# A change to a kernel

A Trainium2 kernel in raw Bass. Each change is traced through the code before it is run; then its result is given, and at the end why.

## The reference

~~~python
import numpy as np
import jax
import jax.numpy as jnp
def _softmax(x, axis=-1):
    return jax.nn.softmax(x, axis=axis)
def _gelu(x):
    return jax.nn.gelu(x, approximate=True)
def _silu(x):
    return jax.nn.silu(x)
def _sigmoid(x):
    return jax.nn.sigmoid(x)
def _layernorm(x, axis=-1, eps=1e-05):
    m = jnp.mean(x, axis=axis, keepdims=True)
    v = jnp.var(x, axis=axis, keepdims=True)
    return (x - m) / jnp.sqrt(v + eps)
def _scatter_add(tgt, idx, src, axis=0):
    return tgt.at[idx].add(src)
def _segment_sum(src, seg, n):
    return jax.ops.segment_sum(src, seg, n)
kernel_name = 'mk_adj_resnorm_d1_adj_r2_c253b2'
def setup_inputs(seed: int=0):
    np.random.seed(seed)
    _w = jnp.asarray
    def _rec_inputs():
        import jax
        import jax.numpy as jnp
        _gk = jax.random.key(seed)
        x = -0.0005207 + 1.001 * jax.random.normal(jax.random.fold_in(_gk, 1), (8192, 128), jnp.float32)
        _w = (1.0 + jnp.arange(8192, dtype=jnp.float32)) ** (-0.5)
        _w = _w / _w.mean()
        _pij = jnp.clip(0.00195312 * _w[:, None] * _w[None, :], 0.0, 1.0)
        _a = jax.random.uniform(jax.random.fold_in(_gk, 2), (8192, 8192)) < _pij
        adj = _a.astype(jnp.int32)
        return (x, adj)
    x, adj = _rec_inputs()
    def _L0_gnn_setup():
        import jax, jax.numpy as jnp
        import numpy as np
        ALPHA = 0.2
        MASK_VAL = -9000000000000000.0
        key = jax.random.key(seed)
        k1, k2, k3, k4 = jax.random.split(key, 4)
        N, Fin, Fout = (4096, 128, 128)
        h = jax.random.normal(k1, (N, Fin), dtype=jnp.float32)
        adj = jax.random.randint(k2, (N, N), 0, 2, dtype=jnp.int32)
        W = jax.random.normal(k3, (Fin, Fout), dtype=jnp.float32) * 0.06
        a = jax.random.normal(k4, (2 * Fout, 1), dtype=jnp.float32) * 0.06
        return {'h': h, 'adj': adj, 'W': W, 'a': a}
    _L0_gnn_all = _L0_gnn_setup()
    _L0_gnn_in = {k: v for k, v in _L0_gnn_all.items() if k in ('W', 'a')}
    del _L0_gnn_all
    return {'x': x, 'adj': adj, 'L0_gnn_W': _L0_gnn_in['W'], 'L0_gnn_a': _L0_gnn_in['a']}
def reference(x, adj, L0_gnn_W, L0_gnn_a):
    import jax
    import jax.numpy as jnp
    def _L0_gnn_ref(h, adj, W, a):
        import jax, jax.numpy as jnp
        import numpy as np
        ALPHA = 0.2
        MASK_VAL = -9000000000000000.0
        Fout = W.shape[1]
        Wh = h @ W
        a1, a2 = (a[:Fout, 0], a[Fout:, 0])
        e = (Wh @ a1)[:, None] + (Wh @ a2)[None, :]
        e = jnp.where(e > 0, e, ALPHA * e)
        e = jnp.where(adj > 0, e, MASK_VAL)
        attention = jax.nn.softmax(e, axis=1)
        h_prime = attention @ Wh
        return jax.nn.elu(h_prime)
    x = _layernorm(x + _L0_gnn_ref(x, adj, L0_gnn_W, L0_gnn_a), axis=-1)
    return x
_drawn_inputs = setup_inputs
def setup_inputs(seed=0):
    import zlib
    import numpy as np
    out = dict(_drawn_inputs(seed))
    spreads = {}
    factors = {}
    for name, (base, spread) in spreads.items():
        noise = np.random.default_rng([zlib.crc32(name.encode()), seed]).standard_normal(out[name].shape)
        drawn = base * np.exp(spread * noise) if base else spread * noise
        out[name] = jnp.asarray(drawn.astype(out[name].dtype))
    for name, factor in factors.items():
        out[name] = (out[name] * factor).astype(out[name].dtype)
    return out
~~~

## The kernel

This version passes the check below. Parts that the changes do not touch are left out, as marked.

~~~python
from contextlib import ExitStack
import concourse.bass as bass
from concourse import mybir
ALU = mybir.AluOpType
ACT = mybir.ActivationFunctionType
F32 = mybir.dt.float32
F16 = mybir.dt.float16
I32 = mybir.dt.int32
AX = mybir.AxisListType
RMAX = bass.bass_isa.ReduceOp.max
P = 128
LEAK = 0.2
LN_EPS = 1e-5
TINY = 1e-30
V_TOP = 16384.0
MASKED = -9e15
NARROW = 8.0
EDGE_GAIN = 100.0
def gat_kernel(nc, x, adj, W, a, out):
    N, D = x.shape
    assert D == P and N % 512 == 0
    RB = 4
    GROUP = RB * P
    NG = N // GROUP
    NC = N // P
    UC = 2
    UNITS = NC // UC
    SC = 4
    SLABS = NC // SC
    SU = SC // UC
    RING = 4
    UB = 4
    EB = UB // SU
    C1 = D + 1
    CW = D + 2
    XR = 4
    VQ = NC // SC
    SLAB = SC * GROUP
    with ExitStack() as ctx:
        def sb(name, shape, dt):
            return ctx.enter_context(nc.sbuf_tensor(name, shape, dt))
        def ps(name, shape, dt):
            return ctx.enter_context(nc.psum_tensor(name, shape, dt))
        def sem(name):
            return ctx.enter_context(nc.semaphore(name))
# ... lines 46 to 49 left out
        V = values[:, :].rearrange("p (c k w) -> p c k w", k=4, w=C1)
        s_row = sb("s_row", [P, N], F32)
        neg_t = sb("neg_t", [P, NC], F32)
        alpha = sb("alpha", [P, NC], F32)
        beta = sb("beta", [P, NC], F32)
        ident = sb("ident", [P, P], F32)
        edge_bias = sb("edge_bias", [P, 1], F32)
        wh_max = sb("wh_max", [P, 1], F32)
        mean_wh = sb("mean_wh", [P, D], F32)
        shared = sb("shared", [P, NC * CW], F32)
        wh = shared[:, :].rearrange("p (c w) -> p c w", w=CW)
# ... lines 61 to 63 left out
        UW = UC * GROUP
# ... lines 65 to 76 left out
        w_in = sb("w_in", [P, CW], F32)
        w_t = sb("w_t", [P, D], F32)
        a_in = sb("a_in", [P, 2], F32)
        ones = sb("ones", [P, P], F32)
        wa1 = sb("wa1", [P, P], F32)
        x_edge = sb("x_edge", [P, XR * GROUP], F32)
        x_nat = [x_edge[:, k * GROUP:(k + 1) * GROUP].rearrange("p (r d) -> p r d", r=RB) for k in range(XR)]
        assert EB * SLAB <= 2 * XR * GROUP
        edge = [x_edge[:, :].bitcast(F16)[:, k * SLAB:(k + 1) * SLAB] for k in range(EB)]
        x_t = [sb(f"x_t{k}", [P, GROUP], F32) for k in range(2)]
        q1 = sb("q1", [P, NC], F32)
        q2 = sb("q2", [P, NC], F32)
        z08 = sb("z08", [P, NC], F32)
        zmin = sb("zmin", [P, NC], F32)
        zmax = sb("zmax", [P, NC], F32)
        stat = sb("stat", [P, 16], F32)
        T_MAX, WH_MAX, T_MIN_NEG, T_NEG, T_NEG_LEAK, WH_INV, TO_TOP, TO_MEAN, RANGE, NARROW_F = (
            slice(k, k + 1) for k in range(3, 13))
        gmax = sb("gmax", [P, NG], F32)
        ident_h = sb("ident_h", [P, P], F16)
        x_res = sb("x_res", [P, RB, D], F32)
        mix = sb("mix", [P, RB, C1], F32)
        scratch = sb("scratch", [P, 2 * 2 * SC * C1], F32)
        v_full = [scratch[:, b * 2 * SC * C1:(b + 1) * 2 * SC * C1].rearrange("p (k c w) -> p k c w", k=2, w=C1)
                  for b in range(2)]
        assert RB * (C1 + 3 * D) <= 4 * SC * C1
        low_part = scratch[:, 0:RB * C1].rearrange("p (r w) -> p r w", w=C1)
        h, hneg, hpos = (scratch[:, RB * C1 + k * GROUP:RB * C1 + (k + 1) * GROUP].rearrange("p (r d) -> p r d", d=D)
                         for k in range(3))
        empty = sb("empty", [P, RB], F32)
        den = sb("den", [P, RB], F32)
        rden = sb("rden", [P, RB], F32)
        rscale = sb("rscale", [P, RB], F32)
        fill = sb("fill", [P, RB, D], F32)
        bn = sb("bn", [P, RB, 6], F32)
        mv = sb("mv", [P, RB, 2], F32)
        numbers = sb("numbers", [P, 4], F32)
        veps = sb("veps", [P, RB], F32)
        rstd = sb("rstd", [P, RB], F32)
        y_out = sb("y_out", [P, RB, D], F32)
        psT = [ps(f"psT{k}", [P, SLAB], F16) for k in range(2)]
        acc = [ps(f"acc{r}", [P, 512], F32) for r in range(RB)]
        p_xt = [psT[k][:, 0:2 * GROUP].bitcast(F32) for k in range(2)]
        p_srow = [psT[k][:, 2 * GROUP:4 * GROUP].bitcast(F32) for k in range(2)]
        p_wh = [[acc[2 * k][:, 0:2 * CW], acc[2 * k + 1][:, 0:2 * CW]] for k in range(2)]
        w_in_landed = sem("w_in_landed")
        x_landed = [sem(f"x_landed{k}") for k in range(XR)]
        slab_landed = [sem(f"slab_landed{k}") for k in range(RING)]
        x_res_landed = sem("x_res_landed")
        out_stored = sem("out_stored")
        consts_ready = sem("consts_ready")
        wt_ready = sem("wt_ready")
        wt_copied = sem("wt_copied")
# ... lines 130 to 132 left out
        wh_ready = sem("wh_ready")
        wh_dve = sem("wh_dve")
        wh_act = sem("wh_act")
        srow_copied = sem("srow_copied")
        gmax_ready = sem("gmax_ready")
        dve_step = sem("dve_step")
        pmax_in = sem("pmax_in")
        pmax_out = sem("pmax_out")
        bias_ready = sem("bias_ready")
        z_ready = sem("z_ready")
        q_ready = sem("q_ready")
        qs_ready = sem("qs_ready")
        full1_ready = sem("full1_ready")
        full2_ready = sem("full2_ready")
        high_ready = sem("high_ready")
        low_parts = sem("low_parts")
        mask_ready = sem("mask_ready")
# ... lines 150 to 166 left out
        inverse_ready = sem("inverse_ready")
        h_ready = sem("h_ready")
        elu_parts = sem("elu_parts")
        res_ready = sem("res_ready")
        bn_done = sem("bn_done")
        mv_ready = sem("mv_ready")
        y_ready = sem("y_ready")
        pool_step = sem("pool_step")
        adj_rows = adj.rearrange("(r p) m -> p r m", p=P)
        x_rows = x.rearrange("(r p) d -> p r d", p=P)
        out_rows = out.rearrange("(r p) d -> p r d", p=P)
        def path_of(eng):
            eng.wait_ge(narrow_ready, 1)
            return eng.value_load(narrow[0:1, 0:1], min_val=0, max_val=1)
        block = ctx.enter_context(nc.Block())
        @block.sync
        def _(sp):
            sp.dma_start(w_in[:, 0:D], W).then_inc(w_in_landed, 16)
            def load_x(b, k, first):
                if not first:
                    sp.wait_ge(xt_ready, b * XR + k - XR + 1)
# ... lines 188 to 214 left out
                with sp.Fori(1, NC) as i:
                    sp.wait_ge(scores_ready, i)
                    sp.dma_start(adj_row, adj_rows[:, bass.ds(i, 1), :]).then_inc(row_landed, 16)
            sp.wait_ge(out_stored, 16 * NG)
        @block.gpsimd
        def _(pool):
            nc.gpsimd.memset(ones[:, :], 1.0).then_inc(pool_step, 1)
# ... lines 222 to 231 left out
            pool.wait_ge(pmax_in, 3)
            nc.gpsimd.partition_all_reduce(stat[:, 3:6], stat[:, 0:3], P, RMAX).then_inc(pmax_out, 1)
            pool.wait_ge(qs_ready, 2)
            def full_values(o, i, first):
                if not first:
                    pool.wait_ge(low_parts, o + i - 1)
                    pool.wait_ge(high_ready, o + i - 1)
                cs = bass.ds((o + i) * SC, SC)
                nc.gpsimd.tensor_tensor(v_full[i][:, 1], wh[:, cs, 0:C1],
                                        q2[:, cs].unsqueeze(2).broadcast_to([P, SC, C1]), ALU.mult
                                        ).then_inc(full2_ready, 1)
            for i in range(2):
                full_values(0, i, True)
            with pool.Fori(1, VQ // 2) as o:
                for i in range(2):
                    full_values(2 * o, i, False)
            def rows(m):
                return m.unsqueeze(2).broadcast_to([P, RB, D])
            def number(k, shape):
                ap = numbers[:, k:k + 1]
                return ap.unsqueeze(2).broadcast_to(shape) if len(shape) == 3 else ap.broadcast_to(shape)
            tt = nc.gpsimd.tensor_tensor
            full, few = [P, RB, D], [P, RB]
            STEPS = 7
# ... lines 256 to 278 left out
                tt(y_out[:, :, :], y_out[:, :, :], rows(rstd[:, :]), ALU.mult).then_inc(y_ready, 1)
                assert n[0] == STEPS, n[0]
            epilogue(0)
            with pool.Fori(1, NG) as g:
                epilogue(g)
        @block.scalar
        def _(act):
            act.dma_start(a_in[:, :], a.rearrange("(k p) o -> p (k o)", p=P),
                          allow_slow_non_contiguous=True).then_inc(w_in_landed, 16)
            def turn_x(g, k):
                act.wait_ge(xt_ready, g + 1)
                if not (type(g) is int and g < 2):
                    act.wait_ge(wh_ready, g - 1)
                nc.scalar.copy(x_t[k][:, :], p_xt[k]).then_inc(xt_copied, 1)
            def keep(g, k):
                act.wait_ge(wh_ready, g + 1)
                nc.scalar.copy(s_row[:, bass.ds(g * GROUP, GROUP)], p_srow[k]).then_inc(srow_copied, 1)
                nc.scalar.copy(wh[:, bass.ds(g * RB + 2, 2), :],
                               p_wh[k][1].rearrange("p (c w) -> p c w", w=CW)).then_inc(wh_act, 1)
            turn_x(0, 0)
            turn_x(1, 1)
            keep(0, 0)
            with act.Fori(1, NG // 2) as b:
                for k in range(2):
                    turn_x(2 * b + k, k)
                    keep(2 * b + k - 1, 1 - k)
            keep(NG - 1, 1)
            act.wait_ge(bias_ready, 2)
            nc.scalar.activation(q1[:, :], neg_t[:, :], ACT.Exp, bias=stat[:, T_NEG], scale=-1.0).then_inc(q_ready, 1)
            nc.scalar.activation(q2[:, :], neg_t[:, :], ACT.Exp, bias=stat[:, T_NEG_LEAK], scale=-LEAK).then_inc(q_ready, 1)
            act.wait_ge(z_ready, 1)
            nc.scalar.activation(alpha[:, :], zmin[:, :], ACT.Exp).then_inc(q_ready, 1)
            nc.scalar.activation(beta[:, :], zmax[:, :], ACT.Exp, scale=-1.0).then_inc(q_ready, 1)
            def edges(k, landed, n, first):
                act.wait_ge(slab_landed[k], 16 * landed)
                if not first:
                    act.wait_ge(psT_ready, n - 1)
                nc.scalar.activation(mask[k % 2][:, :, :], slab[k][:, :, :], ACT.Tanh,
                                     bias=edge_bias[:, 0:1], scale=EDGE_GAIN).then_inc(mask_ready, 1)
            def high_values(o):
                for i in range(2):
                    act.wait_ge(full1_ready, 2 * o + i + 1)
                    act.wait_ge(full2_ready, 2 * o + i + 1)
                    nc.scalar.copy(V[:, bass.ds((2 * o + i) * SC, SC), 0:4:2, :],
                                   v_full[i].rearrange("p k c w -> p c k w")).then_inc(high_ready, 1)
            def turned(n, k, first):
                act.wait_ge(psT_ready, n + 1)
                if not first:
                    act.wait_ge(neg_ready, SU * (n - EB + 1))
                nc.scalar.copy(edge[k % EB], psT[k % 2][:, :]).then_inc(edge_ready, 1)
            high_values(0)
            edges(0, 1, 0, True)
            with act.Fori(1, 3) as o:
                high_values(o)
            edges(1, 1, 1, True)
            with act.Fori(3, 5) as o:
                high_values(o)
            turned(0, 0, True)
            high_values(5)
            turned(1, 1, True)
            high_values(6)
            edges(2, 1, 2, False)
            high_values(7)
            edges(3, 1, 3, False)
            assert VQ == 16
            def evacuate(g):
                act.wait_ge(unit_used, UNITS * g + UNITS)
                for r in range(RB):
                    nc.scalar.activation(low_part[:, r, :], acc[r][:, C1:2 * C1], ACT.Copy,
                                         scale=beta[:, bass.ds(g * RB + r, 1)]).then_inc(low_ready, 1)
            def elu(g):
                act.wait_ge(h_ready, g + 1)
                nc.scalar.activation(hpos[:, :, :], h[:, :, :], ACT.Relu).then_inc(elu_parts, 1)
                nc.scalar.activation(hneg[:, :, :], h[:, :, :], ACT.Relu, scale=-1.0).then_inc(elu_parts, 1)
                act.wait_ge(elu_parts, 3 * g + 2)
                nc.scalar.activation(hneg[:, :, :], hneg[:, :, :], ACT.Exp, scale=-1.0).then_inc(elu_parts, 1)
            def store(g):
                act.wait_ge(y_ready, g + 1)
                act.dma_start(out_rows[:, bass.ds(g * RB, RB), :], y_out[:, :, :]).then_inc(out_stored, 16)
            def load_res(g):
                if type(g) is not int or g > 0:
                    act.wait_ge(res_ready, g)
                act.dma_start(x_res[:, :, :], x_rows[:, bass.ds(g * RB, RB), :]).then_inc(x_res_landed, 16)
            def group(g, first):
                for m in range(RING if first else 0, SLABS):
                    n = g * SLABS + m
                    turned(n - 2, m, False)
                    if m == 3 and not first:
                        evacuate(g - 1)
                    if True:
                        edges(m % RING, g * (SLABS // RING) + m // RING + 1, n, False)
                    if m == 3 and not first:
                        load_res(g - 1)
                    if m == 7 and not first:
                        elu(g - 1)
                    if m == 14 and not first:
                        store(g - 1)
            def general_rows(i):
                act.wait_ge(scores_ready, i + 1)
                nc.scalar.activation(score, score, ACT.Exp, bias=neg_max[:, 0:1]).then_inc(probs_ready, 1)
            def general_group(g):
                load_res(g)
                for r in range(RB):
                    general_rows(g * RB + r)
                elu(g)
                store(g)
            with act.If(path_of(act) == 1):
                group(0, True)
                with act.Fori(1, NG) as g:
                    group(g, False)
                for k in range(2):
                    turned(NG * SLABS - 2 + k, k, False)
                evacuate(NG - 1)
                load_res(NG - 1)
                elu(NG - 1)
                store(NG - 1)
            with act.Else():
                general_group(0)
                with act.Fori(1, NG) as g:
                    general_group(g)
        @block.vector
        def _(dve):
            chained = [0]
            def link(ins):
                ins.then_inc(dve_step, 1)
                chained[0] += 1
                dve.wait_ge(dve_step, chained[0])
            dve.wait_ge(wt_ready, 1)
            nc.vector.tensor_copy(w_t[:, :], p_xt[0][:, 0:D]).then_inc(wt_copied, 1)
            dve.wait_ge(wt_ready, 2)
            dve.wait_ge(consts_ready, 4)
            link(nc.vector.tensor_copy(w_in[:, D:D + 1], p_srow[0][:, 1:2]))
            link(nc.vector.tensor_copy(w_in[:, D + 1:CW], p_srow[0][:, 0:1]))
            nc.vector.tensor_scalar(wa1[:, :], ones[:, :], w_in[:, D + 1:CW], None, ALU.mult).then_inc(wt_copied, 1)
            def keep_wh(g, k):
                dve.wait_ge(wh_ready, g + 1)
                nc.vector.tensor_copy(wh[:, bass.ds(g * RB, 2), :],
                                      p_wh[k][0].rearrange("p (c w) -> p c w", w=CW)).then_inc(wh_dve, 1)
            def largest_wh(g):
                dve.wait_ge(wh_dve, g + 1)
                dve.wait_ge(wh_act, g + 1)
# ... lines 420 to 441 left out
            dve.wait_ge(q_ready, 2)
            nc.vector.tensor_scalar(q1[:, :], q1[:, :], stat[:, TO_TOP], None, ALU.mult).then_inc(qs_ready, 1)
            nc.vector.tensor_scalar(q2[:, :], q2[:, :], stat[:, TO_TOP], None, ALU.mult).then_inc(qs_ready, 1)
            link(nc.vector.tensor_tensor(stat[:, RANGE], stat[:, T_MAX], stat[:, T_MIN_NEG], ALU.add))
            link(nc.vector.tensor_scalar(stat[:, NARROW_F], stat[:, RANGE], NARROW, None, ALU.is_le))
            nc.vector.tensor_copy(narrow[:, :], stat[:, NARROW_F]).then_inc(narrow_ready, 1)
            link(nc.vector.tensor_scalar(z08[:, :], wh[:, :, D + 1], stat[:, T_MAX], 1.0 - LEAK, ALU.add, ALU.mult))
            link(nc.vector.tensor_scalar(zmin[:, :], z08[:, :], 0.0, None, ALU.min))
            nc.vector.tensor_scalar(zmax[:, :], z08[:, :], 0.0, None, ALU.max).then_inc(z_ready, 1)
            dve.wait_ge(qs_ready, 2)
            def full_values(o, i, first):
                if not first:
                    dve.wait_ge(low_parts, o + i - 1)
                    dve.wait_ge(high_ready, o + i - 1)
                cs = bass.ds((o + i) * SC, SC)
                nc.vector.tensor_tensor(v_full[i][:, 0], wh[:, cs, 0:C1],
                                        q1[:, cs].unsqueeze(2).broadcast_to([P, SC, C1]), ALU.mult
                                        ).then_inc(full1_ready, 1)
            def low_values(o, i):
                dve.wait_ge(high_ready, o + i + 1)
                vs = V[:, bass.ds((o + i) * SC, SC)]
                nc.vector.tensor_tensor(vs[:, :, 1:4:2, :], v_full[i].rearrange("p k c w -> p c k w"),
                                        vs[:, :, 0:4:2, :], ALU.subtract).then_inc(low_parts, 1)
            full_values(0, 0, True)
            full_values(0, 1, True)
            with dve.Fori(0, VQ // 2 - 1) as o:
                for i in range(2):
                    low_values(2 * o, i)
                    full_values(2 * o + 2, i, False)
            for i in range(2):
                low_values(VQ - 2, i)
            nc.vector.tensor_scalar(stat[:, TO_MEAN], stat[:, WH_INV], 1.0 / N, None, ALU.mult).then_inc(dve_step, 1)
            chained[0] += 1
            dve.wait_ge(wt_ready, 3)
            dve.wait_ge(dve_step, chained[0])
            nc.vector.tensor_scalar(mean_wh[:, :], acc[3][:, 0:D], stat[:, TO_MEAN], None, ALU.mult).then_inc(mean_taken, 1)
            dve.wait_ge(low_parts, VQ)
            dve.wait_ge(full2_ready, VQ)
            dve.wait_ge(wt_ready, 3)
            dve.wait_ge(srow_copied, NG)
            def split(g, n, c0, u, first):
# ... lines 483 to 506 left out
            def statistics(g):
                dve.wait_ge(res_ready, g + 1)
                for r in range(RB):
                    nc.vector.bn_stats(bn[:, r, :], h[:, r, :]).then_inc(bn_done, 1)
            def aggregate():
                for r in range(RB):
                    ins = nc.vector.bn_aggr(mv[:, r, :], bn[:, r, :])
                ins.then_inc(mv_ready, 1)
# ... lines 515 to 548 left out
                dve.wait_ge(score_step, step + 3)
                nc.vector.tensor_reduce(neg_max[:, :], score, AX.X, ALU.max, negate=True).then_inc(scores_ready, 1)
                general_turns(i + 1, False, lambda q: nc.vector.tensor_copy(x_t[0][:, :], p_xt[0]))
            def general_group(g):
                for r in range(RB):
                    i = g * RB + r
                    general_rows(i)
                    dve.wait_ge(sums_ready, i + 1)
                    nc.vector.tensor_copy(mix[:, r, :], acc[0][:, 0:C1]).then_inc(mix_ready, 1)
                invert(g)
                statistics(g)
                dve.wait_ge(bn_done, RB * g + RB)
                nc.vector.tensor_copy(row_max[:, :], neg_max[:, :])
                aggregate()
            with dve.If(path_of(dve) == 1):
                group(0, True)
                with dve.Fori(1, NG) as g:
                    group(g, False)
                combine(NG - 1)
                invert(NG - 1)
                statistics(NG - 1)
                dve.wait_ge(bn_done, RB * NG)
                aggregate()
            with dve.Else():
                nc.vector.memset(wh[:, :, D], 1.0).then_inc(ones_col, 1)
                nc.vector.memset(wh_max[:, :], 1.0).then_inc(ones_col, 1)
                general_turns(0, True, lambda q: nc.vector.tensor_scalar(
                    t_row[:, bass.ds(q * GROUP, GROUP)], p_xt[0], -1.0, None, ALU.mult))
                dve.wait_ge(turn_copied, NC // RB)
                general_group(0)
                with dve.Fori(1, NG) as g:
                    general_group(g)
        @block.tensor
        def _(pe):
            mm = nc.tensor.matmul
            pe.wait_ge(w_in_landed, 32)
            pe.wait_ge(consts_ready, 4)
            nc.tensor.transpose(p_xt[0][:, 0:D], w_in[:, 0:D], ident[:, :]).then_inc(wt_ready, 1)
            pe.wait_ge(wt_copied, 1)
            mm(p_srow[0][:, 0:2], w_t[:, :], a_in[:, :], start=True, stop=True).then_inc(wt_ready, 1)
            pe.wait_ge(wt_copied, 2)
            def turn_x(b, i):
                g, k = b * XR + i, i % 2
                pe.wait_ge(x_landed[i], 16 * (b + 1))
                if not (type(g) is int and g < 2):
                    pe.wait_ge(xt_copied, g - 1)
                for r in range(RB):
                    ins = nc.tensor.transpose(p_xt[k][:, r * P:(r + 1) * P], x_nat[i][:, r, :], ident[:, :])
                ins.then_inc(xt_ready, 1)
            def project_x(g, k):
                pe.wait_ge(xt_copied, g + 1)
                if not (type(g) is int and g < 2):
                    pe.wait_ge(wh_dve, g - 1)
                    pe.wait_ge(wh_act, g - 1)
                    pe.wait_ge(srow_copied, g - 1)
                mm(p_srow[k], wa1[:, :], x_t[k][:, :], start=True, stop=True)
                for r in range(RB):
                    ins = mm(p_wh[k][r // 2][:, (r % 2) * CW:(r % 2 + 1) * CW], x_t[k][:, r * P:(r + 1) * P],
                             w_in[:, :], start=True, stop=True)
                ins.then_inc(wh_ready, 1)
            for i in range(XR):
                turn_x(0, i)
                if i:
                    project_x(i - 1, (i - 1) % 2)
            with pe.Fori(1, NG // XR) as b:
                for i in range(XR):
                    turn_x(b, i)
                    project_x(b * XR + i - 1, (i - 1) % 2)
            project_x(NG - 1, 1)
            pe.wait_ge(wh_dve, NG)
            pe.wait_ge(wh_act, NG)
            for c in range(NC):
                ins = mm(acc[3][:, 0:D], ones[:, :], wh[:, c, 0:D], start=(c == 0), stop=(c == NC - 1))
# ... lines 622 to 665 left out
            QUADS = NC // RB
# ... lines 667 to 716 left out
_INS = ["x", "adj", "L0_gnn_W", "L0_gnn_a"]
def kernel(**inputs):
# ... lines 719 to 724 left out
    for name in _INS:
        a = _np.ascontiguousarray(inputs[name])
        arrays[f"in_{name}_dram"] = a
        args.append(nc.dram_tensor(f"in_{name}_dram", a.shape, _mybir.dt.from_np(a.dtype), kind="ExternalInput").ap())
    shape = inputs["x"].shape
    args.append(nc.dram_tensor("out_0_dram", shape, _mybir.dt.float32, kind="ExternalOutput").ap())
# ... lines 731 to 734 left out
~~~

## The check

Each version is built for the chip and then run in the instruction-level simulator with its race detector on. The run must end, and the outputs must be finite and agree with the reference within bounds. A version can fail by a data race, a semaphore race, a deadlock, NaN or inf, wrong values, a read of memory that it has not written, or a refusal by the build. The simulator fills memory that was never written with NaN and refuses most reads of bytes that still belong to an earlier tile.

## Change 1, to the kernel above

~~~diff
--- before.py
+++ after.py
@@ -35,6 +35,7 @@
     CW = D + 2
     XR = 4
     VQ = NC // SC
+    VB = 4
     SLAB = SC * GROUP
     with ExitStack() as ctx:
         def sb(name, shape, dt):
@@ -78,7 +79,7 @@
         w_t = sb("w_t", [P, D], F32)
         a_in = sb("a_in", [P, 2], F32)
         ones = sb("ones", [P, P], F32)
-        wa1 = sb("wa1", [P, P], F32)
+        s_cols = [sb(f"s_cols{k}", [P, RB], F32) for k in range(2)]
         x_edge = sb("x_edge", [P, XR * GROUP], F32)
         x_nat = [x_edge[:, k * GROUP:(k + 1) * GROUP].rearrange("p (r d) -> p r d", r=RB) for k in range(XR)]
         assert EB * SLAB <= 2 * XR * GROUP
@@ -94,26 +95,24 @@
             slice(k, k + 1) for k in range(3, 13))
         gmax = sb("gmax", [P, NG], F32)
         ident_h = sb("ident_h", [P, P], F16)
-        x_res = sb("x_res", [P, RB, D], F32)
-        mix = sb("mix", [P, RB, C1], F32)
-        scratch = sb("scratch", [P, 2 * 2 * SC * C1], F32)
+        scratch = sb("scratch", [P, VB * 2 * SC * C1], F32)
         v_full = [scratch[:, b * 2 * SC * C1:(b + 1) * 2 * SC * C1].rearrange("p (k c w) -> p k c w", k=2, w=C1)
-                  for b in range(2)]
-        assert RB * (C1 + 3 * D) <= 4 * SC * C1
-        low_part = scratch[:, 0:RB * C1].rearrange("p (r w) -> p r w", w=C1)
-        h, hneg, hpos = (scratch[:, RB * C1 + k * GROUP:RB * C1 + (k + 1) * GROUP].rearrange("p (r d) -> p r d", d=D)
-                         for k in range(3))
+                  for b in range(VB)]
+        assert 2 * RB * C1 + 6 * GROUP <= VB * 2 * SC * C1
+        low_part, mix = (scratch[:, k * RB * C1:(k + 1) * RB * C1].rearrange("p (r w) -> p r w", w=C1)
+                         for k in range(2))
+        wide = scratch[:, 2 * RB * C1:]
+        x_res, fill, h, hneg, hpos, y_out = (
+            wide[:, k * GROUP:(k + 1) * GROUP].rearrange("p (r d) -> p r d", d=D) for k in range(6))
         empty = sb("empty", [P, RB], F32)
         den = sb("den", [P, RB], F32)
         rden = sb("rden", [P, RB], F32)
         rscale = sb("rscale", [P, RB], F32)
-        fill = sb("fill", [P, RB, D], F32)
         bn = sb("bn", [P, RB, 6], F32)
         mv = sb("mv", [P, RB, 2], F32)
         numbers = sb("numbers", [P, 4], F32)
         veps = sb("veps", [P, RB], F32)
         rstd = sb("rstd", [P, RB], F32)
-        y_out = sb("y_out", [P, RB, D], F32)
         psT = [ps(f"psT{k}", [P, SLAB], F16) for k in range(2)]
         acc = [ps(f"acc{r}", [P, 512], F32) for r in range(RB)]
         p_xt = [psT[k][:, 0:2 * GROUP].bitcast(F32) for k in range(2)]
@@ -133,6 +132,9 @@
         wh_ready = sem("wh_ready")
         wh_dve = sem("wh_dve")
         wh_act = sem("wh_act")
+        s_cols_dve = sem("s_cols_dve")
+        s_cols_act = sem("s_cols_act")
+        srow_ready = sem("srow_ready")
         srow_copied = sem("srow_copied")
         gmax_ready = sem("gmax_ready")
         dve_step = sem("dve_step")
@@ -142,8 +144,8 @@
         z_ready = sem("z_ready")
         q_ready = sem("q_ready")
         qs_ready = sem("qs_ready")
-        full1_ready = sem("full1_ready")
-        full2_ready = sem("full2_ready")
+        full_dve = sem("full_dve")
+        full_pool = sem("full_pool")
         high_ready = sem("high_ready")
         low_parts = sem("low_parts")
         mask_ready = sem("mask_ready")
@@ -169,6 +171,8 @@
         elu_parts = sem("elu_parts")
         res_ready = sem("res_ready")
         bn_done = sem("bn_done")
+        rstd_ready = sem("rstd_ready")
+        last_step = sem("last_step")
         mv_ready = sem("mv_ready")
         y_ready = sem("y_ready")
         pool_step = sem("pool_step")
@@ -181,7 +185,6 @@
         block = ctx.enter_context(nc.Block())
         @block.sync
         def _(sp):
-            sp.dma_start(w_in[:, 0:D], W).then_inc(w_in_landed, 16)
             def load_x(b, k, first):
                 if not first:
                     sp.wait_ge(xt_ready, b * XR + k - XR + 1)
@@ -215,7 +218,7 @@
                 with sp.Fori(1, NC) as i:
                     sp.wait_ge(scores_ready, i)
                     sp.dma_start(adj_row, adj_rows[:, bass.ds(i, 1), :]).then_inc(row_landed, 16)
-            sp.wait_ge(out_stored, 16 * NG)
+            sp.wait_ge(out_stored, 16 * (NG + 1))
         @block.gpsimd
         def _(pool):
             nc.gpsimd.memset(ones[:, :], 1.0).then_inc(pool_step, 1)
@@ -232,19 +235,19 @@
             pool.wait_ge(pmax_in, 3)
             nc.gpsimd.partition_all_reduce(stat[:, 3:6], stat[:, 0:3], P, RMAX).then_inc(pmax_out, 1)
             pool.wait_ge(qs_ready, 2)
-            def full_values(o, i, first):
-                if not first:
-                    pool.wait_ge(low_parts, o + i - 1)
-                    pool.wait_ge(high_ready, o + i - 1)
-                cs = bass.ds((o + i) * SC, SC)
-                nc.gpsimd.tensor_tensor(v_full[i][:, 1], wh[:, cs, 0:C1],
-                                        q2[:, cs].unsqueeze(2).broadcast_to([P, SC, C1]), ALU.mult
-                                        ).then_inc(full2_ready, 1)
-            for i in range(2):
-                full_values(0, i, True)
-            with pool.Fori(1, VQ // 2) as o:
-                for i in range(2):
-                    full_values(2 * o, i, False)
+            def full_values(o, first):
+                for i in range(VB):
+                    if not first:
+                        pool.wait_ge(low_parts, VB * (o - 1) + i + 1)
+                        pool.wait_ge(high_ready, VB * (o - 1) + i + 1)
+                    cs = bass.ds((o * VB + i) * SC, SC)
+                    for k, q in ((1, q2), (0, q1)) if i == VB - 1 else ((1, q2),):
+                        nc.gpsimd.tensor_tensor(v_full[i][:, k], wh[:, cs, 0:C1],
+                                                q[:, cs].unsqueeze(2).broadcast_to([P, SC, C1]), ALU.mult
+                                                ).then_inc(full_pool, 1)
+            full_values(0, True)
+            with pool.Fori(1, VQ // VB) as o:
+                full_values(o, False)
             def rows(m):
                 return m.unsqueeze(2).broadcast_to([P, RB, D])
             def number(k, shape):
@@ -279,10 +282,15 @@
                 tt(y_out[:, :, :], y_out[:, :, :], rows(rstd[:, :]), ALU.mult).then_inc(y_ready, 1)
                 assert n[0] == STEPS, n[0]
             epilogue(0)
-            with pool.Fori(1, NG) as g:
+            with pool.Fori(1, NG - 1) as g:
                 epilogue(g)
+            pool.wait_ge(mv_ready, NG)
+            tt(veps[:, :], mv[:, :, 1], number(2, few), ALU.add).then_inc(pool_step, 1)
+            pool.wait_ge(pool_step, 2 + (NG - 1) * STEPS + 1)
+            tt(rstd[:, :], veps[:, :], number(3, few), ALU.pow).then_inc(rstd_ready, 1)
         @block.scalar
         def _(act):
+            act.dma_start(w_in[:, 0:D], W).then_inc(w_in_landed, 16)
             act.dma_start(a_in[:, :], a.rearrange("(k p) o -> p (k o)", p=P),
                           allow_slow_non_contiguous=True).then_inc(w_in_landed, 16)
             def turn_x(g, k):
@@ -290,57 +298,72 @@
                 if not (type(g) is int and g < 2):
                     act.wait_ge(wh_ready, g - 1)
                 nc.scalar.copy(x_t[k][:, :], p_xt[k]).then_inc(xt_copied, 1)
-            def keep(g, k):
+            def keep_wh(g, k):
                 act.wait_ge(wh_ready, g + 1)
+                if not (type(g) is int and g < 2):
+                    act.wait_ge(srow_ready, g - 1)
+                half = p_wh[k][1].rearrange("p (c w) -> p c w", w=CW)
+                nc.scalar.copy(s_cols[k][:, 2:4], half[:, :, D + 1]).then_inc(s_cols_act, 1)
+                nc.scalar.copy(wh[:, bass.ds(g * RB + 2, 2), :], half).then_inc(wh_act, 1)
+            def keep_s(g, k):
+                act.wait_ge(srow_ready, g + 1)
                 nc.scalar.copy(s_row[:, bass.ds(g * GROUP, GROUP)], p_srow[k]).then_inc(srow_copied, 1)
-                nc.scalar.copy(wh[:, bass.ds(g * RB + 2, 2), :],
-                               p_wh[k][1].rearrange("p (c w) -> p c w", w=CW)).then_inc(wh_act, 1)
             turn_x(0, 0)
             turn_x(1, 1)
-            keep(0, 0)
-            with act.Fori(1, NG // 2) as b:
+            keep_wh(0, 0)
+            for g in range(2, 4):
+                turn_x(g, g % 2)
+                keep_wh(g - 1, 1 - g % 2)
+                keep_s(g - 2, g % 2)
+            with act.Fori(2, NG // 2) as b:
                 for k in range(2):
                     turn_x(2 * b + k, k)
-                    keep(2 * b + k - 1, 1 - k)
-            keep(NG - 1, 1)
+                    keep_wh(2 * b + k - 1, 1 - k)
+                    keep_s(2 * b + k - 2, k)
+            keep_wh(NG - 1, 1)
+            keep_s(NG - 2, 0)
+            keep_s(NG - 1, 1)
             act.wait_ge(bias_ready, 2)
             nc.scalar.activation(q1[:, :], neg_t[:, :], ACT.Exp, bias=stat[:, T_NEG], scale=-1.0).then_inc(q_ready, 1)
             nc.scalar.activation(q2[:, :], neg_t[:, :], ACT.Exp, bias=stat[:, T_NEG_LEAK], scale=-LEAK).then_inc(q_ready, 1)
-            act.wait_ge(z_ready, 1)
-            nc.scalar.activation(alpha[:, :], zmin[:, :], ACT.Exp).then_inc(q_ready, 1)
-            nc.scalar.activation(beta[:, :], zmax[:, :], ACT.Exp, scale=-1.0).then_inc(q_ready, 1)
+            def factors():
+                act.wait_ge(z_ready, 1)
+                nc.scalar.activation(alpha[:, :], zmin[:, :], ACT.Exp).then_inc(q_ready, 1)
+                nc.scalar.activation(beta[:, :], zmax[:, :], ACT.Exp, scale=-1.0).then_inc(q_ready, 1)
             def edges(k, landed, n, first):
                 act.wait_ge(slab_landed[k], 16 * landed)
                 if not first:
                     act.wait_ge(psT_ready, n - 1)
                 nc.scalar.activation(mask[k % 2][:, :, :], slab[k][:, :, :], ACT.Tanh,
                                      bias=edge_bias[:, 0:1], scale=EDGE_GAIN).then_inc(mask_ready, 1)
-            def high_values(o):
-                for i in range(2):
-                    act.wait_ge(full1_ready, 2 * o + i + 1)
-                    act.wait_ge(full2_ready, 2 * o + i + 1)
-                    nc.scalar.copy(V[:, bass.ds((2 * o + i) * SC, SC), 0:4:2, :],
+            def high_values(o, some):
+                for i in some:
+                    act.wait_ge(full_dve, (VB - 1) * o + min(i + 1, VB - 1))
+                    act.wait_ge(full_pool, (VB + 1) * o + i + 1 + (i == VB - 1))
+                    nc.scalar.copy(V[:, bass.ds((VB * o + i) * SC, SC), 0:4:2, :],
                                    v_full[i].rearrange("p k c w -> p c k w")).then_inc(high_ready, 1)
             def turned(n, k, first):
                 act.wait_ge(psT_ready, n + 1)
                 if not first:
                     act.wait_ge(neg_ready, SU * (n - EB + 1))
                 nc.scalar.copy(edge[k % EB], psT[k % 2][:, :]).then_inc(edge_ready, 1)
-            high_values(0)
+            assert VQ // VB == 4 and EB == 2
+            early, late = (0, 1), (2, 3)
+            high_values(0, early)
+            factors()
             edges(0, 1, 0, True)
-            with act.Fori(1, 3) as o:
-                high_values(o)
+            high_values(0, late)
+            high_values(1, early)
             edges(1, 1, 1, True)
-            with act.Fori(3, 5) as o:
-                high_values(o)
+            high_values(1, late)
+            high_values(2, early)
             turned(0, 0, True)
-            high_values(5)
+            high_values(2, late)
             turned(1, 1, True)
-            high_values(6)
+            high_values(3, early)
             edges(2, 1, 2, False)
-            high_values(7)
+            high_values(3, late)
             edges(3, 1, 3, False)
-            assert VQ == 16
             def evacuate(g):
                 act.wait_ge(unit_used, UNITS * g + UNITS)
                 for r in range(RB):
@@ -365,8 +388,7 @@
                     turned(n - 2, m, False)
                     if m == 3 and not first:
                         evacuate(g - 1)
-                    if True:
-                        edges(m % RING, g * (SLABS // RING) + m // RING + 1, n, False)
+                    edges(m % RING, g * (SLABS // RING) + m // RING + 1, n, False)
                     if m == 3 and not first:
                         load_res(g - 1)
                     if m == 7 and not first:
@@ -382,6 +404,13 @@
                     general_rows(g * RB + r)
                 elu(g)
                 store(g)
+            def last_group(g):
+                for r in range(RB):
+                    act.wait_ge(last_step, 2 * RB + r + 1)
+                    nc.scalar.activation(hneg[:, r, :], hneg[:, r, :], ACT.Exp).then_inc(elu_parts, 1)
+                for r in range(0, RB, 2):
+                    act.wait_ge(y_ready, g + r + 2)
+                    act.dma_start(out_rows[:, g * RB + r:g * RB + r + 2, :], y_out[:, r:r + 2, :]).then_inc(out_stored, 16)
             with act.If(path_of(act) == 1):
                 group(0, True)
                 with act.Fori(1, NG) as g:
@@ -389,13 +418,15 @@
                 for k in range(2):
                     turned(NG * SLABS - 2 + k, k, False)
                 evacuate(NG - 1)
-                load_res(NG - 1)
-                elu(NG - 1)
-                store(NG - 1)
             with act.Else():
+                act.wait_ge(low_parts, VQ)
                 general_group(0)
-                with act.Fori(1, NG) as g:
+                with act.Fori(1, NG - 1) as g:
                     general_group(g)
+                for r in range(RB):
+                    general_rows((NG - 1) * RB + r)
+            load_res(NG - 1)
+            last_group(NG - 1)
         @block.vector
         def _(dve):
             chained = [0]
@@ -404,16 +435,17 @@
                 chained[0] += 1
                 dve.wait_ge(dve_step, chained[0])
             dve.wait_ge(wt_ready, 1)
-            nc.vector.tensor_copy(w_t[:, :], p_xt[0][:, 0:D]).then_inc(wt_copied, 1)
+            nc.vector.tensor_copy(w_t[:, :], p_wh[0][0][:, 0:D]).then_inc(wt_copied, 1)
             dve.wait_ge(wt_ready, 2)
-            dve.wait_ge(consts_ready, 4)
-            link(nc.vector.tensor_copy(w_in[:, D:D + 1], p_srow[0][:, 1:2]))
-            link(nc.vector.tensor_copy(w_in[:, D + 1:CW], p_srow[0][:, 0:1]))
-            nc.vector.tensor_scalar(wa1[:, :], ones[:, :], w_in[:, D + 1:CW], None, ALU.mult).then_inc(wt_copied, 1)
+            nc.vector.tensor_copy(w_in[:, D:D + 1], p_srow[0][:, 1:2]).then_inc(wt_copied, 1)
+            nc.vector.tensor_copy(w_in[:, D + 1:CW], p_srow[0][:, 0:1]).then_inc(wt_copied, 1)
             def keep_wh(g, k):
                 dve.wait_ge(wh_ready, g + 1)
-                nc.vector.tensor_copy(wh[:, bass.ds(g * RB, 2), :],
-                                      p_wh[k][0].rearrange("p (c w) -> p c w", w=CW)).then_inc(wh_dve, 1)
+                if not (type(g) is int and g < 2):
+                    dve.wait_ge(srow_ready, g - 1)
+                half = p_wh[k][0].rearrange("p (c w) -> p c w", w=CW)
+                nc.vector.tensor_copy(s_cols[k][:, 0:2], half[:, :, D + 1]).then_inc(s_cols_dve, 1)
+                nc.vector.tensor_copy(wh[:, bass.ds(g * RB, 2), :], half).then_inc(wh_dve, 1)
             def largest_wh(g):
                 dve.wait_ge(wh_dve, g + 1)
                 dve.wait_ge(wh_act, g + 1)
@@ -442,41 +474,42 @@
             dve.wait_ge(q_ready, 2)
             nc.vector.tensor_scalar(q1[:, :], q1[:, :], stat[:, TO_TOP], None, ALU.mult).then_inc(qs_ready, 1)
             nc.vector.tensor_scalar(q2[:, :], q2[:, :], stat[:, TO_TOP], None, ALU.mult).then_inc(qs_ready, 1)
+            dve.wait_ge(qs_ready, 2)
+            def full_values(o, i, first):
+                if not first:
+                    dve.wait_ge(low_parts, VB * (o - 1) + i + 1)
+                    dve.wait_ge(high_ready, VB * (o - 1) + i + 1)
+                cs = bass.ds((o * VB + i) * SC, SC)
+                nc.vector.tensor_tensor(v_full[i][:, 0], wh[:, cs, 0:C1],
+                                        q1[:, cs].unsqueeze(2).broadcast_to([P, SC, C1]), ALU.mult
+                                        ).then_inc(full_dve, 1)
+            def low_values(o, i):
+                dve.wait_ge(high_ready, o * VB + i + 1)
+                vs = V[:, bass.ds((o * VB + i) * SC, SC)]
+                nc.vector.tensor_tensor(vs[:, :, 1:4:2, :], v_full[i].rearrange("p k c w -> p c k w"),
+                                        vs[:, :, 0:4:2, :], ALU.subtract).then_inc(low_parts, 1)
+            for i in range(VB - 1):
+                full_values(0, i, True)
             link(nc.vector.tensor_tensor(stat[:, RANGE], stat[:, T_MAX], stat[:, T_MIN_NEG], ALU.add))
             link(nc.vector.tensor_scalar(stat[:, NARROW_F], stat[:, RANGE], NARROW, None, ALU.is_le))
             nc.vector.tensor_copy(narrow[:, :], stat[:, NARROW_F]).then_inc(narrow_ready, 1)
             link(nc.vector.tensor_scalar(z08[:, :], wh[:, :, D + 1], stat[:, T_MAX], 1.0 - LEAK, ALU.add, ALU.mult))
             link(nc.vector.tensor_scalar(zmin[:, :], z08[:, :], 0.0, None, ALU.min))
             nc.vector.tensor_scalar(zmax[:, :], z08[:, :], 0.0, None, ALU.max).then_inc(z_ready, 1)
-            dve.wait_ge(qs_ready, 2)
-            def full_values(o, i, first):
-                if not first:
-                    dve.wait_ge(low_parts, o + i - 1)
-                    dve.wait_ge(high_ready, o + i - 1)
-                cs = bass.ds((o + i) * SC, SC)
-                nc.vector.tensor_tensor(v_full[i][:, 0], wh[:, cs, 0:C1],
-                                        q1[:, cs].unsqueeze(2).broadcast_to([P, SC, C1]), ALU.mult
-                                        ).then_inc(full1_ready, 1)
-            def low_values(o, i):
-                dve.wait_ge(high_ready, o + i + 1)
-                vs = V[:, bass.ds((o + i) * SC, SC)]
-                nc.vector.tensor_tensor(vs[:, :, 1:4:2, :], v_full[i].rearrange("p k c w -> p c k w"),
-                                        vs[:, :, 0:4:2, :], ALU.subtract).then_inc(low_parts, 1)
-            full_values(0, 0, True)
-            full_values(0, 1, True)
-            with dve.Fori(0, VQ // 2 - 1) as o:
-                for i in range(2):
-                    low_values(2 * o, i)
-                    full_values(2 * o + 2, i, False)
-            for i in range(2):
-                low_values(VQ - 2, i)
+            with dve.Fori(0, VQ // VB - 1) as o:
+                for i in range(VB):
+                    low_values(o, i)
+                    if i >= 1:
+                        full_values(o + 1, i - 1, False)
+            for i in range(VB):
+                low_values(VQ // VB - 1, i)
             nc.vector.tensor_scalar(stat[:, TO_MEAN], stat[:, WH_INV], 1.0 / N, None, ALU.mult).then_inc(dve_step, 1)
             chained[0] += 1
             dve.wait_ge(wt_ready, 3)
             dve.wait_ge(dve_step, chained[0])
             nc.vector.tensor_scalar(mean_wh[:, :], acc[3][:, 0:D], stat[:, TO_MEAN], None, ALU.mult).then_inc(mean_taken, 1)
             dve.wait_ge(low_parts, VQ)
-            dve.wait_ge(full2_ready, VQ)
+            dve.wait_ge(full_pool, VQ // VB * (VB + 1))
             dve.wait_ge(wt_ready, 3)
             dve.wait_ge(srow_copied, NG)
             def split(g, n, c0, u, first):
@@ -549,26 +582,58 @@
                 dve.wait_ge(score_step, step + 3)
                 nc.vector.tensor_reduce(neg_max[:, :], score, AX.X, ALU.max, negate=True).then_inc(scores_ready, 1)
                 general_turns(i + 1, False, lambda q: nc.vector.tensor_copy(x_t[0][:, :], p_xt[0]))
-            def general_group(g):
+            def general_sums(g):
                 for r in range(RB):
                     i = g * RB + r
                     general_rows(i)
                     dve.wait_ge(sums_ready, i + 1)
                     nc.vector.tensor_copy(mix[:, r, :], acc[0][:, 0:C1]).then_inc(mix_ready, 1)
+            def general_group(g):
+                general_sums(g)
                 invert(g)
                 statistics(g)
                 dve.wait_ge(bn_done, RB * g + RB)
                 nc.vector.tensor_copy(row_max[:, :], neg_max[:, :])
                 aggregate()
+            def last_group(g):
+                invert(g)
+                dve.wait_ge(inverse_ready, 2 * g + 2)
+                link(nc.vector.tensor_scalar(rscale[:, :], rden[:, :], wh_max[:, 0:1], None, ALU.mult))
+                dve.wait_ge(res_ready, g)
+                for r in range(RB):
+                    nc.vector.scalar_tensor_tensor(fill[:, r, :], mean_wh[:, :], empty[:, r:r + 1], mix[:, r, 0:D],
+                                                   ALU.mult, ALU.add).then_inc(last_step, 1)
+                for r in range(RB):
+                    dve.wait_ge(last_step, r + 1)
+                    dve.wait_ge(y_ready, g)
+                    nc.vector.tensor_scalar(h[:, r, :], fill[:, r, :], rscale[:, r:r + 1], None,
+                                            ALU.mult).then_inc(last_step, 1)
+                for r in range(RB):
+                    dve.wait_ge(last_step, RB + r + 1)
+                    nc.vector.tensor_scalar(hneg[:, r, :], h[:, r, :], 0.0, None, ALU.min).then_inc(last_step, 1)
+                for r in range(RB):
+                    dve.wait_ge(elu_parts, 3 * g + r + 1)
+                    nc.vector.scalar_tensor_tensor(hpos[:, r, :], hneg[:, r, :], -1.0, h[:, r, :],
+                                                   ALU.add, ALU.max).then_inc(last_step, 1)
+                dve.wait_ge(x_res_landed, 16 * (g + 1))
+                for r in range(RB):
+                    dve.wait_ge(last_step, 3 * RB + r + 1)
+                    nc.vector.tensor_tensor(h[:, r, :], hpos[:, r, :], x_res[:, r, :], ALU.add).then_inc(last_step, 1)
+                for r in range(RB):
+                    dve.wait_ge(last_step, 4 * RB + r + 1)
+                    nc.vector.bn_stats(bn[:, r, :], h[:, r, :]).then_inc(bn_done, 1)
+                dve.wait_ge(bn_done, RB * g + RB)
+                aggregate()
+                dve.wait_ge(rstd_ready, 1)
+                dve.wait_ge(out_stored, 16 * g)
+                for r in range(RB):
+                    nc.vector.tensor_scalar(y_out[:, r, :], h[:, r, :], mv[:, r, 0:1], rstd[:, r:r + 1],
+                                            ALU.subtract, ALU.mult).then_inc(y_ready, 1)
             with dve.If(path_of(dve) == 1):
                 group(0, True)
                 with dve.Fori(1, NG) as g:
                     group(g, False)
                 combine(NG - 1)
-                invert(NG - 1)
-                statistics(NG - 1)
-                dve.wait_ge(bn_done, RB * NG)
-                aggregate()
             with dve.Else():
                 nc.vector.memset(wh[:, :, D], 1.0).then_inc(ones_col, 1)
                 nc.vector.memset(wh_max[:, :], 1.0).then_inc(ones_col, 1)
@@ -576,17 +641,15 @@
                     t_row[:, bass.ds(q * GROUP, GROUP)], p_xt[0], -1.0, None, ALU.mult))
                 dve.wait_ge(turn_copied, NC // RB)
                 general_group(0)
-                with dve.Fori(1, NG) as g:
+                with dve.Fori(1, NG - 1) as g:
                     general_group(g)
+                general_sums(NG - 1)
+            last_group(NG - 1)
         @block.tensor
         def _(pe):
             mm = nc.tensor.matmul
             pe.wait_ge(w_in_landed, 32)
             pe.wait_ge(consts_ready, 4)
-            nc.tensor.transpose(p_xt[0][:, 0:D], w_in[:, 0:D], ident[:, :]).then_inc(wt_ready, 1)
-            pe.wait_ge(wt_copied, 1)
-            mm(p_srow[0][:, 0:2], w_t[:, :], a_in[:, :], start=True, stop=True).then_inc(wt_ready, 1)
-            pe.wait_ge(wt_copied, 2)
             def turn_x(b, i):
                 g, k = b * XR + i, i % 2
                 pe.wait_ge(x_landed[i], 16 * (b + 1))
@@ -600,21 +663,40 @@
                 if not (type(g) is int and g < 2):
                     pe.wait_ge(wh_dve, g - 1)
                     pe.wait_ge(wh_act, g - 1)
-                    pe.wait_ge(srow_copied, g - 1)
-                mm(p_srow[k], wa1[:, :], x_t[k][:, :], start=True, stop=True)
+                    pe.wait_ge(s_cols_dve, g - 1)
+                    pe.wait_ge(s_cols_act, g - 1)
                 for r in range(RB):
                     ins = mm(p_wh[k][r // 2][:, (r % 2) * CW:(r % 2 + 1) * CW], x_t[k][:, r * P:(r + 1) * P],
                              w_in[:, :], start=True, stop=True)
                 ins.then_inc(wh_ready, 1)
-            for i in range(XR):
+            def turn_s(g, k):
+                pe.wait_ge(s_cols_dve, g + 1)
+                pe.wait_ge(s_cols_act, g + 1)
+                if not (type(g) is int and g < 2):
+                    pe.wait_ge(srow_copied, g - 1)
+                for r in range(RB):
+                    ins = nc.tensor.transpose(p_srow[k][:, r * P:(r + 1) * P],
+                                              s_cols[k][:, r:r + 1].broadcast_to([P, P]), ident[:, :])
+                ins.then_inc(srow_ready, 1)
+            nc.tensor.transpose(p_wh[0][0][:, 0:D], w_in[:, 0:D], ident[:, :]).then_inc(wt_ready, 1)
+            turn_x(0, 0)
+            pe.wait_ge(wt_copied, 1)
+            mm(p_srow[0][:, 0:2], w_t[:, :], a_in[:, :], start=True, stop=True).then_inc(wt_ready, 1)
+            turn_x(0, 1)
+            pe.wait_ge(wt_copied, 3)
+            project_x(0, 0)
+            for i in range(2, XR):
                 turn_x(0, i)
-                if i:
-                    project_x(i - 1, (i - 1) % 2)
+                project_x(i - 1, (i - 1) % 2)
+                turn_s(i - 2, i % 2)
             with pe.Fori(1, NG // XR) as b:
                 for i in range(XR):
                     turn_x(b, i)
                     project_x(b * XR + i - 1, (i - 1) % 2)
+                    turn_s(b * XR + i - 2, i % 2)
             project_x(NG - 1, 1)
+            turn_s(NG - 2, 0)
+            turn_s(NG - 1, 1)
             pe.wait_ge(wh_dve, NG)
             pe.wait_ge(wh_act, NG)
             for c in range(NC):
~~~

### Trace

**Step 1. The diff in order.**
- `VB = 4`; `wa1` goes, `s_cols[2]` ([P,4] each) comes.
- `scratch` holds four `v_full` buffers; `mix, x_res, fill, y_out` become views of it, as `low_part, h, hneg, hpos` already were.
- Semaphores `s_cols_dve`, `s_cols_act`, `srow_ready`, `rstd_ready`, `last_step` are new; `full1/2_ready` become `full_dve/full_pool`.
- The W load moves to the ACT queue; SP's last wait becomes `16 * (NG + 1)`.
- Pool: `full_values` over four buffers, also doing k=0 of buffer 3; the last epilogue shrinks to `veps`/`rstd`.
- ACT: `keep` splits into `keep_wh`/`keep_s`; `factors` moves; `high_values` is regrouped; `last_group` replaces the last `elu`/`store`.
- DVE: W setup reads `p_wh[0][0]`, loses a `consts_ready` wait and two links; `full_values`/`low_values` are reordered; `last_group` is new.
- PE: setup is interleaved with `turn_x`; `turn_s` replaces the `wa1` matmul.

**Step 2. Space and overlap.** N=8192, D=128: C1=129, NC=64, NG=16, VQ=16. One `v_full` is 2·4·129=1032 floats. Scratch grows by 8256 bytes, and `s_cols` adds 32. Removed: 512+2048+2064+2048+2048=8720. Use falls. `low_part` and `mix` take 0..1031, exactly `v_full[0]`; six views of 512 end at 4104, within 4128.

**Step 3. Setup on PE and DVE.** Is the W transpose overwritten before it is read? It writes bank acc[0]; `turn_x(0,0)` writes the first bank of psT[0]. `project_x(0,0)`, which writes acc[0], follows `pe.wait_ge(wt_copied, 3)`, so all three DVE copies are complete. That wait also covers columns D and D+1 of `w_in`, and `p_srow[0]` before `turn_s(0,0)`. The lost `consts_ready` wait: PE waits for 4 before the `wt_ready` that DVE awaits. Both loads raise `w_in_landed`, and the only printed wait is the full 32.

**Step 4. s_cols and the score row.** Column D+1 of `w_in` is `p_srow[0][:, 0:1]`, the column `wa1` broadcast. DVE fills columns 0:2, ACT 2:4, matching chunks r=0..3. `turn_s` transposes a column repeated 128 times: every output partition holds the 128 scores, written at r·128. The output is fp32 in PSUM, one 2 KiB bank, and a zero step is in the free dimension, so partitions still come from dim 0.

Reuse: `keep_wh(2,0)` waits `srow_ready >= 1`, so `turn_s(0)` has read `s_cols[0]`. `turn_s(2,0)` waits `srow_copied >= 1`, so `keep_s(0)` has read the bank. `project_x(2,0)` waits 1 on `wh_dve`, `wh_act` and both `s_cols` counts.

**Step 5. Can that pipeline lock?** PE: turn_x 0, 1, project 0, turn_x 2, project 1, turn_s 0, turn_x 3, project 2, turn_s 1. ACT: turn_x 0, 1, keep_wh 0, turn_x 2, keep_wh 1, keep_s 0, turn_x 3, keep_wh 2, keep_s 1. `project_x(1)` needs `xt_copied` 2, available early. `turn_s(0)` needs `s_cols_act` 1, from keep_wh 0. `keep_wh(2)` needs `wh_ready` 3; project 2 needs `xt_copied` 3, from ACT's turn_x 2, earlier. Middle trip b=1, i=0: turn_x 4 needs `xt_copied` 3, project 3 needs 4, turn_s 2 needs `s_cols` 3; ACT offers each before its keep_wh 3. The tail turns 14 and 15 on PE, and ACT keeps 14 and 15. No cycle.

**Step 6. Does a later write to psT meet keep_s(15)?** `wh_act` no longer follows the s_row copy. The slab transposes are left out. A printed chain exists: the mask they consume is made by ACT's `edges`, issued after `keep_s`, and the Trainium skill's PSUM page gives ScalarE's queue as strict FIFO. The direct wait, if any, is not printed.

**Step 7. Value buffers.** Pool counts per round: 1, 2, 3, then 4 and 5 for buffer 3. ACT's `full_pool` wait is 5o+i+1, plus 1 at i=3: 1,2,3,5. `full_dve` waits 3o+1,2,3,3. Round 3 ends at 20 and 12; DVE's later wait is 4·5=20. Refill of buffer 0 for o=1: Pool waits `low_parts >= 1` and `high_ready >= 1`. DVE refills buffer i−1 after issuing low i, waiting `low_parts >= 4o+i`, precisely that buffer's reader. Buffer 3's k=0 comes from Pool, with q1 behind `qs_ready` 2.

ACT's `factors` after two buffers needs `z_ready`, which DVE reaches without any ACT result beyond `q_ready` 2. ACT's eight half rounds cover 0..15 in order, so low and high values cannot wait on each other in a ring.

**Step 8. Views against v_full.** Could the x_res DMA land before `low_values` finish? Narrow path: `load_res(0)` follows `evacuate(0)`, behind `unit_used`; the units stem from DVE's split, issued after `low_parts` VQ and `full_pool` 20. General path: ACT has `act.wait_ge(low_parts, VQ)` first. DVE's own `mix` writes follow its two waits.

**Step 9. last_group, g=15.** `last_step`: fill 1–4, h 5–8, hneg 9–12, hpos 13–16, sum 17–20. ACT waits 9..12; DVE waits 1.., 5.., 13.., 17... All match. `elu_parts` stands at 45 after fifteen groups; the wait is 46..49. The formula max(exp(min(h,0))−1, h) is ELU.

Is `rscale` overwritten while Pool reads it for group 14? The printed `res_ready` wait comes after that write, which looks late. However `statistics(14)` on DVE waits `res_ready` 15; in the general path it is printed, in the narrow path it sits in `group`, left out. The residual sum descends from Pool's scaled h. `invert`'s two increments of `inverse_ready` are also unseen; 2g+2 fits two per group.

**Step 10. Tail counts.** `y_ready`: Pool gives 15, DVE waits for 15 before adding four; ACT waits 17 and 19, each after two rows, in DVE order. Stores: 15·16+32=272=16·17, SP's wait. `out_stored >= 240` guards `y_out`. `rstd_ready` follows `mv_ready` 16 and one step: `2 + 15·7 + 1` matches a base of 2, whose lines are left out. Old `mv`, `bn`, `rstd` readers end before `y_ready` 15. `x_res_landed` 256 is one load per group, gated by `res_ready` 15. The closing `tensor_scalar` uses two fp32 pointer scalars, of one dtype as the VectorE page asks.

**Step 11. Link after branches.** `link` in `last_group` relies on `chained` equalling the run count; no printed branch line calls `link`, and removing two calls lowers both alike.

**Step 12. Weighing.** No fault follows from a printed line. The riskiest access is the x_res load into former `v_full` memory, closed by `act.wait_ge(low_parts, VQ)` in one path and the `unit_used` chain in the other. Residual risk lies in the psT hand-over of step 6 and the unseen `invert` and `pool_step` bases. The forecast is a pass.

Verdict before the run: it passes the check (chance of passing: 77 in 100).

### Result

The version passed the check.

## Why change 1 passed

A near version failed with a data race:

~~~text
PsumBankConflict: PSUM bank conflict (core 0): Activation READ(acc1) and the earlier DVE READ(acc1) both use PSUM bank 5, partitions 0-31, and nothing orders them: the earlier instruction is DVE instruction #5 and engine Activation is only synchronized with DVE instructions through #3.
Prior Instruction I-1043 : DVE TensorCopy out=[dt.float32@s_cols0_set+2:[[4, 128], [1, 2]]] in=[dt.float32@acc1_set+129:[[512, 128], [130, 2]]]  update:S[s_cols_ready]++1
Current Instruction I-476 : ACT TensorCopy wait:S[wh_ready]>=1 out=[dt.float32@shared_set+260:[[8320, 128], [1, 260]]] in=[dt.float32@acc1_set:[[512, 128], [1, 260]]]  update:S[wh_act]++1
~~~

From that version to this one (the hunks that bear on the fault; 2 others are left out):

~~~diff
--- before.py
+++ after.py
@@ -133,5 +133,6 @@
         wh_dve = sem("wh_dve")
         wh_act = sem("wh_act")
-        s_cols_ready = sem("s_cols_ready")
+        s_cols_dve = sem("s_cols_dve")
+        s_cols_act = sem("s_cols_act")
         srow_ready = sem("srow_ready")
         srow_copied = sem("srow_copied")
@@ -300,6 +301,9 @@
             def keep_wh(g, k):
                 act.wait_ge(wh_ready, g + 1)
-                nc.scalar.copy(wh[:, bass.ds(g * RB + 2, 2), :],
-                               p_wh[k][1].rearrange("p (c w) -> p c w", w=CW)).then_inc(wh_act, 1)
+                if not (type(g) is int and g < 2):
+                    act.wait_ge(srow_ready, g - 1)
+                half = p_wh[k][1].rearrange("p (c w) -> p c w", w=CW)
+                nc.scalar.copy(s_cols[k][:, 2:4], half[:, :, D + 1]).then_inc(s_cols_act, 1)
+                nc.scalar.copy(wh[:, bass.ds(g * RB + 2, 2), :], half).then_inc(wh_act, 1)
             def keep_s(g, k):
                 act.wait_ge(srow_ready, g + 1)
@@ -435,8 +444,7 @@
                 if not (type(g) is int and g < 2):
                     dve.wait_ge(srow_ready, g - 1)
-                part = [p_wh[k][i].rearrange("p (c w) -> p c w", w=CW) for i in range(2)]
-                for i in range(2):
-                    nc.vector.tensor_copy(s_cols[k][:, 2 * i:2 * i + 2], part[i][:, :, D + 1]).then_inc(s_cols_ready, 1)
-                nc.vector.tensor_copy(wh[:, bass.ds(g * RB, 2), :], part[0]).then_inc(wh_dve, 1)
+                half = p_wh[k][0].rearrange("p (c w) -> p c w", w=CW)
+                nc.vector.tensor_copy(s_cols[k][:, 0:2], half[:, :, D + 1]).then_inc(s_cols_dve, 1)
+                nc.vector.tensor_copy(wh[:, bass.ds(g * RB, 2), :], half).then_inc(wh_dve, 1)
             def largest_wh(g):
                 dve.wait_ge(wh_dve, g + 1)
@@ -656,5 +664,6 @@
                     pe.wait_ge(wh_dve, g - 1)
                     pe.wait_ge(wh_act, g - 1)
-                    pe.wait_ge(s_cols_ready, 2 * (g - 1))
+                    pe.wait_ge(s_cols_dve, g - 1)
+                    pe.wait_ge(s_cols_act, g - 1)
                 for r in range(RB):
                     ins = mm(p_wh[k][r // 2][:, (r % 2) * CW:(r % 2 + 1) * CW], x_t[k][:, r * P:(r + 1) * P],
@@ -662,5 +671,6 @@
                 ins.then_inc(wh_ready, 1)
             def turn_s(g, k):
-                pe.wait_ge(s_cols_ready, 2 * (g + 1))
+                pe.wait_ge(s_cols_dve, g + 1)
+                pe.wait_ge(s_cols_act, g + 1)
                 if not (type(g) is int and g < 2):
                     pe.wait_ge(srow_copied, g - 1)
~~~

The near version broke on PSUM sharing while the score columns are gathered. `p_wh[0]` is `[acc[0], acc[1]]`, and after `wh_ready` both DVE and ACT read it with nothing ordering one against the other. In the passing version DVE touches only `p_wh[k][0]` and ACT only `p_wh[k][1]`. ACT's line `nc.scalar.copy(s_cols[k][:, 2:4], half[:, :, D + 1])` takes the column from the bank that ACT already reads for `wh`.

In the near version DVE looped `for i in range(2)` over both halves. Its second copy is the message's I-1043, writing `s_cols0_set+2` from `acc1_set+129`. ACT's I-476 reads `acc1_set` after `wait:S[wh_ready]>=1`. ACT was synchronized with DVE only through #3, short of DVE instruction #5, which fits the third `wt_copied` increment reaching ACT by way of PE.

The deciding rule is in the message and on the Trainium skill's PSUM page: two engines on one bank and quadrant collide, reads against reads included. Splitting `s_cols_ready` into `s_cols_dve` and `s_cols_act` lets PE await both writers; `turn_s` waits for `g + 1` of each.

On a chip. No chip run of this version is shown, and a pass in the simulator leaves that open.

The trace in hindsight. The forecast was right. Step 4 comes nearest to deciding it: "DVE fills columns 0:2, ACT 2:4" states the split. Yet the trace never asks which banks those copies read: acc[0] or acc[2] for DVE, acc[1] or acc[3] for ACT. The risk that the near version met was therefore passed over, and step 12 named another access as the riskiest.

Steps 6, 8, 9 and 10 leaned partly on left-out lines: the slab transposes, `split`, `invert` and the `pool_step` base. The pass settles those doubts for the path the check ran. Which branch of `path_of` that was is not printed, so the other branch counts as not run.

To carry over. When a change adds a second read of a PSUM tile that several engines evacuate, list for each bank every engine that touches it, reads included, and find the wait between each pair.
